# A change to a kernel

A Trainium2 kernel in raw Bass. Each change is traced through the code before it is run; then its result is given, and at the end why.

## The inputs

From the reference program:

~~~python
kernel_name = 'mk_xattn_seq_d1_seqx_r4_1e631f'
~~~

The reference program's inputs, by name, type and shape:

~~~text
x: float32 [32, 256, 256]
ctx_768: float32 [32, 256, 192]
L0_xattn_ln1_g: float32 [256]
L0_xattn_ln1_b: float32 [256]
L0_xattn_ln2_g: float32 [256]
L0_xattn_ln2_b: float32 [256]
L0_xattn_ln3_g: float32 [256]
L0_xattn_ln3_b: float32 [256]
L0_xattn_sa_wq: float32 [256, 1024]
L0_xattn_sa_wk: float32 [256, 1024]
L0_xattn_sa_wv: float32 [256, 1024]
L0_xattn_sa_wo: float32 [1024, 256]
L0_xattn_sa_bo: float32 [256]
L0_xattn_ca_wq: float32 [256, 1024]
L0_xattn_ca_wk: float32 [192, 1024]
L0_xattn_ca_wv: float32 [192, 1024]
L0_xattn_ca_wo: float32 [1024, 256]
L0_xattn_ca_bo: float32 [256]
L0_xattn_ff_w1: float32 [256, 2048]
L0_xattn_ff_b1: float32 [2048]
L0_xattn_ff_w2: float32 [1024, 256]
L0_xattn_ff_b2: float32 [256]
~~~

## The kernel

This version passes the check below. Parts that the changes do not touch are left out, as marked.

~~~python
from contextlib import ExitStack
from concourse import mybir
F32 = mybir.dt.float32
F32R = mybir.dt.float32r
ALU = mybir.AluOpType
ACT = mybir.ActivationFunctionType
AX_X = mybir.AxisListType.X
P = 128
D = 256
DK = D // P
S = 256
IT = S // P
H = 16
DH = 64
# ... lines 15 to 24 stand in the diff
DFF = 4 * D
FT = DFF // P
WCOLS = 2048
# ... lines 28 to 42 stand in the diff
            return self.total - self._size(DRAIN)
        return self.before_loop
# ... lines 45 to 76 stand in the diff
    if not (isinstance(value, int) and value <= 0):
        eng.wait_ge(sem, value)
def over_batches(eng, batches, iteration, unroll=1):
# ... lines 80 to 86 left out
def block_kernel(nc, x, ctx, ln1_g, ln1_b, ln2_g, ln2_b, ln3_g, ln3_b, sa_wq, sa_wk, sa_wv, sa_wo, sa_bo,
                 ca_wq, ca_wk, ca_wv, ca_wo, ca_bo, ff_w1, ff_b1, ff_w2, ff_b2, out):
    B = x.shape[0]
    DC = ctx.shape[2]
    stack = ExitStack()
    with stack:
        def sb(name, shape, dt=F32):
            return stack.enter_context(nc.sbuf_tensor(name, shape, dt))
        def psum(name, shape):
            return stack.enter_context(nc.psum_tensor(name, shape, F32))
        def sem(name):
            return stack.enter_context(nc.semaphore(name))
        x_sa = nc.dram_tensor("x_sa_dram", (B, S, D), F32).ap()
        x_ca = nc.dram_tensor("x_ca_dram", (B, S, D), F32).ap()
        s_ps = psum("s_ps", [P, 2, 2, IT * S])
        pt_ps = psum("pt_ps", [P, 2, 2 * S])
        unit_ps = psum("unit_ps", [P, 2, 2 * S])
# ... lines 104 to 111 stand in the diff
        neg_half = sb("neg_half", [P, IT])
        eps = sb("eps", [P, IT])
        x_ln = sb("x_ln", [P, IT, D])
        x_n = sb("x_n", [P, IT, D])
        ctx_in = sb("ctx_in", [P, IT, DK * P])
        x_res = sb("x_res", [P, IT, D])
        x_rb = sb("x_rb", [P, IT, D])
        x_out = sb("x_out", [P, IT, D])
        bn = sb("bn", [P, IT, 6])
# ... lines 121 to 135 stand in the diff
        a_lo = sb("a_lo", [P, PAIRS, S], F32R)
        gate = sb("gate", [P, 2, S])
        PARAMS = 16 * 8
        const_ready = sem("const_ready")
        ident_zero = sem("ident_zero")
        norm_ld = sem("norm_ld")
        param_ld = sem("param_ld")
# ... lines 143 to 145 left out
        class NormSemaphores:
            def __init__(self, name):
                self.x_ld = sem(f"{name}_x_ld")
                self.res_ld = sem(f"{name}_res_ld")
# ... lines 150 to 161 stand in the diff
                super().__init__(name)
                self.norm, self.x_in, self.x_to, self.weights, self.w0, self.before = norm, x_in, x_to, weights, w0, before
# ... lines 164 to 170 stand in the diff
                self.v_full = sem(f"{name}_v_full")
                self.s_full = sem(f"{name}_s_full")
                self.max_done = sem(f"{name}_max_done")
                self.exp_done = sem(f"{name}_exp_done")
                self.inv_done = sem(f"{name}_inv_done")
                self.norm_done = sem(f"{name}_norm_done")
                self.pt_full = sem(f"{name}_pt_full")
                self.pt_left = sem(f"{name}_pt_left")
                self.pt_right = sem(f"{name}_pt_right")
                self.o_full = sem(f"{name}_o_full")
                self.a_hi_done = sem(f"{name}_a_hi_done")
                self.wo_full = sem(f"{name}_wo_full")
                self.unit_done = sem(f"{name}_unit_done")
        class FeedForwardPass(NormSemaphores):
# ... lines 185 to 191 stand in the diff
                self.u_hi = sem(f"{name}_u_hi")
                self.u_lo = sem(f"{name}_u_lo")
                self.w2_full = sem(f"{name}_w2_full")
                self.y_done = sem(f"{name}_y_done")
        sa = AttentionPass("sa", 0, x, x_sa, False, [(sa_wq, SCALE), (sa_wk, 1.0), (sa_wv, 1.0), (sa_wo, 1.0)], 0, None)
        ca = AttentionPass("ca", 1, x_sa, x_ca, True, [(ca_wq, SCALE), (ca_wk, 1.0), (ca_wv, 1.0), (ca_wo, 1.0)], 4, sa)
        ff = FeedForwardPass("ff", 2, x_ca)
        passes = (sa, ca)
        after = {sa: ca, ca: ff}
        w1_v = ff_w1.rearrange("(k p) n -> p k n", p=P)
        staged = [(w, scale, slot) for ph in passes for slot, (w, scale) in enumerate(ph.weights)]
        staged += [(w1_v[:, 0, :], 1.0, 0), (w1_v[:, 1, :], 1.0, 1), (ff_w2, 1.0, 2)]
        assert DC - P == P // 2
        def w_pieces(n):
# ... lines 206 to 208 left out
            if w.shape[0] == DC:
                last = slice(DA, 2 * DA)
                return [(w[0:P, :], slice(0, P), slice(0, DA)), (w[P:, :], LEFT, last), (w[P:, :], RIGHT, last)]
# ... lines 212 to 225 stand in the diff
            return (ph, t + 1) if "nxt" in parts and not (parts == FILL and ph is not sa) else None
        def tiles(a):
            return a.rearrange("(i p) d -> p i d", p=P)
        def f32(a):
            return a.bitcast(F32)
        block = stack.enter_context(nc.Block())
        @block.sync
        def _(sp):
# ... lines 234 to 248 left out
            def attention(ph):
                def iteration(t, parts, _parity):
# ... lines 251 to 257 left out
                    if "prv" in parts:
                        sp.wait_ge(ph.unit_done, ph.units.through(t, ("wo", 1, 1), parts))
                        sp.dma_start(tiles(ph.x_to[t - 1]), x_out[:]).then_inc(ph.stored, 16)
                        sp.wait_ge(ph.stored, 16 * t)
                    if "cur" in parts:
                        at_least(sp, ph.xrb_done, t)
# ... lines 264 to 271 stand in the diff
                load_weight(n)
            load_norm(1, ln2_g, ln2_b, param_ld)
            load_norm(2, ln3_g, ln3_b, param_ld)
            sp.dma_start(b1_col[:], ff_b1.rearrange("(k p) -> p k", p=P),
                         allow_slow_non_contiguous=True).then_inc(param_ld, 16)
# ... lines 277 to 293 left out
        def _(pe):
            def three(a_hi, a_lo, b_hi, b_lo):
                return [(a_hi, b_hi), (a_hi, b_lo), (a_lo, b_hi)]
            def product(dst, terms, start=True, stop=True):
                for n, (a, b) in enumerate(terms):
                    last = nc.tensor.matmul(dst, a, b, start=start and n == 0, stop=stop and n == len(terms) - 1)
                return last
            def attention(ph):
# ... lines 302 to 308 stand in the diff
                        for n, (q, k) in enumerate(((qk_hi, qk_hi), (qk_hi, qk_lo), (qk_lo, qk_hi))):
                            for hd, part in enumerate((LEFT, RIGHT)):
                                last = nc.tensor.matmul(s_ps[:, m % 2, hd, it * S:(it + 1) * S], q[part, r, 0, rows],
                                                        k[part, r, 1, :], start=n == 0, stop=n == 2)
                    last.then_inc(ph.s_full, 1)
                def transpose_probs(t, m):
                    g = t * PAIRS + m
                    pe.wait_ge(ph.norm_done, g + 1)
                    at_least(pe, ph.pt_left, g)
                    at_least(pe, ph.pt_right, g)
                    for hd in range(2):
# ... lines 320 to 340 stand in the diff
                        m = unit[1]
                        if parts == FILL and m == 0:
                            pe.wait_ge(w_done, ph.w0 + 2)
                        cols = slice(m * P, (m + 1) * P)
                        product(bank[:, 0:S], projection(0, cols, 0, slice(0, S)))
# ... lines 346 to 352 stand in the diff
                                [term for m in range(half * HALF, (half + 1) * HALF)
# ... lines 354 to 366 stand in the diff
                        if parts == FILL and jt == 0:
                            pe.wait_ge(w_done, ph.w0 + 3)
                        rows = slice(jt * P, (jt + 1) * P)
                        cols = slice(c * HALF * P, (c + 1) * HALF * P)
                        product(bank, [(h, w) for w, h in projection(2, cols, ph.kv, rows)]).then_inc(ph.v_full, 1)
                    else:
# ... lines 373 to 378 left out
                        src = (x_n, ctx_in)[side]
                        for n, k in enumerate(chunks):
                            for it in range(IT):
                                last = nc.tensor.transpose(bank[:, n * S + it * P:n * S + (it + 1) * P],
                                                           src[:, it, k * P:(k + 1) * P], ident[:])
                        last.then_inc(ph.x_full, 1)
# ... lines 385 to 403 stand in the diff
                        pe.wait_ge(w_done, ph.w0 + 4)
                over_batches(pe, B, iteration)
# ... lines 406 to 419 left out
            def down(b, m):
# ... lines 421 to 423 left out
                for it, bank in enumerate((unit_ps[:, 0, :], unit_ps[:, 1, :])):
# ... lines 425 to 428 left out
                    if m == FT - 1:
                        last.then_inc(ff.w2_full, 1)
            def iteration(t, parts, parity):
                if parts == START:
                    pe.wait_ge(w_done, len(staged) - 1)
# ... lines 434 to 441 stand in the diff
                                                           x_n[:, it, k * P:(k + 1) * P], ident[:])
                        last.then_inc(ff.x_full, 1)
# ... lines 444 to 451 left out
        def _(act):
            def split_weight(n):
                act.wait_ge(stage_ld[n % STAGES], 16 * sum(len(w_pieces(k)) for k in range(n % STAGES, n + 1, STAGES)))
                _, scale, slot = staged[n]
                nc.scalar.activation(w_hi[:, slot, :], w_stage[:, n % STAGES, :], ACT.Copy, scale=scale).then_inc(w_hi_done, 1)
            def attention(ph):
                def split_probs(t, m):
                    act.wait_ge(ph.pt_full, t * PAIRS + m + 1)
                    nc.scalar.copy(pT[:, m % 2, 0, :], pt_ps[:, 0, :]).then_inc(ph.pt_left, 1)
# ... lines 461 to 469 stand in the diff
                    bank = unit_ps[:, ph.units.bank(unit, parts), :]
                    if unit[0] == "qk":
                        act.wait_ge(ph.qk_full, b * PAIRS + unit[1] + 1)
# ... lines 473 to 512 stand in the diff
            act.wait_ge(param_ld, PARAMS)
            def gelu(t, m):
                g = t * FT + m
                act.wait_ge(ff.p_full, g + 1)
                at_least(act, ff.hid_done, g - 1)
                nc.scalar.activation(gate[:, m % 2, :], s_ps[:, m % 4 // 2, m % 2, S:2 * S], ACT.Gelu,
                                     bias=b1_col[:, FT + m:FT + m + 1]).then_inc(ff.gate_done, 1)
# ... lines 520 to 522 left out
            def iteration(t, parts, parity):
                for m in range(FT):
                    if "cur" in parts:
                        gelu(t, m)
                        if m:
# ... lines 528 to 538 stand in the diff
            def split_weight(n):
                dve.wait_ge(w_hi_done, n + 1)
                _, scale, slot = staged[n]
                nc.vector.scalar_tensor_tensor(w_lo[:, slot, :], w_stage[:, n % STAGES, :], scale, f32(w_hi[:, slot, :]),
                                               ALU.mult, ALU.subtract).then_inc(w_done, 1)
            def norm_statistics(ph, b):
                dve.wait_ge(ph.x_ld, 16 * (b + 1))
# ... lines 546 to 580 stand in the diff
                    if unit[0] == "qk":
                        r = unit[1] % RING
                        dve.wait_ge(ph.qk_hi, b * PAIRS + unit[1] + 1)
# ... lines 584 to 592 stand in the diff
                        op = nc.vector.tensor_copy(v_f[:, jt, c * PAIRS:(c + 1) * PAIRS, :], bank.rearrange("p (h d) -> p h d", d=DH))
# ... lines 594 to 601 stand in the diff
                            op = nc.vector.tensor_tensor(dst[rows, side, k, :], bank[rows, n * S:(n + 1) * S],
                                                         f32(hT_hi[rows, side, k, :]), ALU.subtract)
                    else:
                        _, half, it = unit
                        dve.wait_ge(ph.wo_full, 4 * b + 2 * half + it + 1)
                        if half == 0:
                            dve.wait_ge(ph.xrb_done, b + 1)
                            op = nc.vector.tensor_tensor(x_out[:, it, :], bank[:, 0:D], x_rb[:, it, :], ALU.add)
                        else:
                            dve.wait_ge(ph.unit_done, ph.units.through(t, ("wo", 0, it), parts))
# ... lines 612 to 652 stand in the diff
            def gated(t, m):
                g = t * FT + m
                dve.wait_ge(ff.gate_done, g + 1)
# ... lines 656 to 658 left out
            def iteration(t, parts, parity):
                for m in range(FT):
# ... lines 661 to 667 left out
                    if m == 1 and "prv" in parts:
                        dve.wait_ge(ff.xrb_done, t)
                        for it, bank in enumerate((unit_ps[:, 0, :], unit_ps[:, 1, :])):
                            dve.wait_ge(ff.w2_full, IT * (t - 1) + it + 1)
                            nc.vector.tensor_tensor(x_out[:, it, :], bank[:, 0:D], x_rb[:, it, :], ALU.add).then_inc(ff.y_done, 1)
                    if m == 2 and nxt:
# ... lines 674 to 685 stand in the diff
            nc.gpsimd.memset(neg_half[:], -0.5).then_inc(const_ready, 1)
            nc.gpsimd.memset(eps[:], EPS).then_inc(const_ready, 1)
            nc.gpsimd.memset(ident[:], 0.0).then_inc(ident_zero, 1)
# ... lines 689 to 697 left out
            def residual(ph, b, bias):
                pool.wait_ge(ph.res_ld, 16 * (b + 1))
                nc.gpsimd.tensor_tensor(x_rb[:], x_res[:], out_bias[:, bias:bias + 1, :].broadcast_to([P, IT, D]),
                                        ALU.add).then_inc(ph.xrb_done, 1)
# ... lines 702 to 720 stand in the diff
            def hidden_lo(t, m):
                pool.wait_ge(ff.u_hi, t * FT + m + 1)
                nc.gpsimd.tensor_tensor(a_lo[:, m, :], hid[:, m % 2, :], f32(a_hi[:, m, :]), ALU.subtract).then_inc(ff.u_lo, 1)
# ... lines 724 to 751 left out
~~~

## The check

Each version is built for the chip and then run in the instruction-level simulator with its race detector on. The run must end, and the outputs must be finite and agree with the reference within bounds. A version can fail by a data race, a semaphore race, a deadlock, NaN or inf, wrong values, a read of memory that it has not written, or a refusal by the build. The simulator fills memory that was never written with NaN and refuses most reads of bytes that still belong to an earlier tile.

## Change 1, to the kernel above

~~~diff
--- before.py
+++ after.py
@@ -15,10 +15,8 @@
 DA = H * DH
 PAIRS = H // 2
 HALF = PAIRS // 2
-LEAD = 2
+STEPS = PAIRS // 2
 RING = 4
-T_LAG, O_LAG = 2, 3
-X_STEP = PAIRS - LEAD
 STAGES = 4
 EPS = 1e-5
 SCALE = DH ** -0.5
@@ -28,15 +26,15 @@
 FILL, START, STEADY, LAST, DRAIN = ("nxt",), ("cur", "nxt"), ("prv", "cur", "nxt"), ("prv", "cur"), ("prv",)
 LEFT, RIGHT = slice(0, DH), slice(DH, 2 * DH)
 class Units:
-    def __init__(self, x_units, batches):
-        self.order = [unit for m in range(PAIRS) for unit in units_of(m, x_units)]
+    def __init__(self, batches):
+        self.order = [unit for n in range(STEPS) for group in units_of(n) for unit in group]
         self.batches = batches
         self.before_loop = self._size(FILL) + self._size(START)
         self.total = self.before_loop + (batches - 2) * len(self.order) + self._size(LAST) + self._size(DRAIN)
         assert len(self.order) % 2 == 0
     def _size(self, parts):
         return sum(part in parts for _, part in self.order)
-    def _ahead(self, t, parts):
+    def _ahead(self, parts):
         if parts in (FILL, START):
             return self._size(FILL) if parts == START else 0
         if parts == DRAIN:
@@ -45,32 +43,28 @@
     def _place(self, unit, parts):
         return [u for u, part in self.order if part in parts].index(unit)
     def through(self, t, unit, parts):
-        n = self._ahead(t, parts) + self._place(unit, parts) + 1
+        n = self._ahead(parts) + self._place(unit, parts) + 1
         return (t - 1) * len(self.order) + n if parts in (STEADY, LAST) else n
     def ahead(self, t, parts):
-        n = self._ahead(t, parts)
+        n = self._ahead(parts)
         return (t - 1) * len(self.order) + n if parts in (STEADY, LAST) else n
-    def through_qk(self, t, m, parts):
-        if m >= LEAD:
-            return self.through(t, ("qk", m), parts)
+    def through_qk(self, t, n, parts):
+        if n:
+            return self.through(t, ("qk", 2 * n + 1), parts)
         before = [u for u, part in self.order if part in (FILL if parts == START else STEADY)]
-        return self.ahead(t, parts) - (len(before) - before.index(("qk", m)) - 1)
+        return self.ahead(t, parts) - (len(before) - before.index(("qk", 1)) - 1)
     def bank(self, unit, parts):
-        return (self._ahead(None, parts) + self._place(unit, parts)) % 2
-def units_of(m, x_units):
-    other = [(("v", 0, 1), "cur"), (("wo", 0, 0), "prv"), (("wo", 0, 1), "prv"), (("v", 1, 0), "cur"),
-             (("v", 1, 1), "cur"), (("wo", 1, 0), "prv"), (("wo", 1, 1), "prv"), (("v", 0, 0), "nxt")][m]
-    qk = (("qk", m + LEAD), "cur") if m < PAIRS - LEAD else (("qk", m + LEAD - PAIRS), "nxt")
-    o = (("o", m - O_LAG), "cur") if m >= O_LAG else (("o", m - O_LAG + PAIRS), "prv")
-    return [(("x", i), "nxt") for i in range(x_units if m == X_STEP else 0)] + [other, qk, o]
-def units_around(m, x_units, in_x_step):
-    ahead, before = in_x_step if m == X_STEP else (0, 3) if m == X_STEP - 1 else (0, 2)
-    units = units_of(m, x_units)
-    return units[:ahead], units[ahead:ahead + before], units[ahead + before:]
-def pair_behind(t, m, lag, parts):
-    if m >= lag:
-        return (t, m - lag) if "cur" in parts else None
-    return (t - 1, m - lag + PAIRS) if "prv" in parts else None
+        return (self._ahead(parts) + self._place(unit, parts)) % 2
+def units_of(n):
+    return (([(("qk", 2), "cur")], [(("qk", 3), "cur"), (("wo", 0, 0), "prv")], [(("wo", 0, 1), "prv"), (("o", 3), "prv")]),
+           ([(("qk", 4), "cur")], [(("qk", 5), "cur"), (("v", 1, 0), "cur")], [(("v", 1, 1), "cur"), (("o", 0), "cur")]),
+           ([(("qk", 6), "cur")], [(("qk", 7), "cur"), (("wo", 1, 0), "prv"), (("x", 0), "nxt")],
+            [(("wo", 1, 1), "prv"), (("x", 1), "nxt"), (("o", 1), "cur")]),
+           ([(("qk", 0), "nxt")], [(("qk", 1), "nxt"), (("v", 0, 0), "nxt")], [(("v", 0, 1), "nxt"), (("o", 2), "cur")]))[n]
+def step_behind(t, n, parts):
+    if n:
+        return (t, n - 1) if "cur" in parts else None
+    return (t - 1, STEPS - 1) if "prv" in parts else None
 def batch_of(t, part):
     return t - 1 if part == "prv" else t if part == "cur" else t + 1
 def at_least(eng, sem, value):
@@ -104,8 +98,8 @@
         w_hi = sb("w_hi", [P, 4, WCOLS], F32R)
         w_lo = sb("w_lo", [P, 4, WCOLS], F32R)
         w_stage = sb("w_stage", [P, STAGES, WCOLS])
-        ln_gain = sb("ln_gain", [P, 3, D])
-        ln_bias = sb("ln_bias", [P, 3, D])
+        ln_gain = sb("ln_gain", [P, 3, DK])
+        ln_bias = sb("ln_bias", [P, 3, DK])
         b1_col = sb("b1_col", [P, 2 * FT])
         out_bias = sb("out_bias", [P, 3, D])
         ident = sb("ident", [P, P])
@@ -121,15 +115,16 @@
         mean_var = sb("mean_var", [P, IT, 2])
         var_eps = sb("var_eps", [P, IT])
         rstd = sb("rstd", [P, IT])
+        hT = sb("hT", [P, DK, S])
         hT_hi = sb("hT_hi", [P, 2, DK, S], F32R)
         hT_lo = sb("hT_lo", [P, 2, DK, S], F32R)
         qk_hi = sb("qk_hi", [P, RING, 2, S], F32R)
         qk_lo = sb("qk_lo", [P, RING, 2, S], F32R)
         v_f = sb("v_f", [P, IT, H, DH])
-        probs = sb("probs", [P, 2, 2 * IT, S])
-        neg_max = sb("neg_max", [P, 2, 2 * IT])
-        row_sum = sb("row_sum", [P, 2, 2 * IT])
-        row_inv = sb("row_inv", [P, 2, 2 * IT])
+        probs = sb("probs", [P, RING, 2 * IT, S])
+        neg_max = sb("neg_max", [P, RING, 2 * IT])
+        row_sum = sb("row_sum", [P, RING, 2 * IT])
+        row_inv = sb("row_inv", [P, RING, 2 * IT])
         pT = sb("pT", [P, 2, 2, 2 * S])
         hid = sb("hid", [P, 2, S])
         a_hi = sb("a_hi", [P, PAIRS, S], F32R)
@@ -150,12 +145,12 @@
                 self.stored = sem(f"{name}_stored")
                 self.bn_done = sem(f"{name}_bn_done")
                 self.stats_done = sem(f"{name}_stats_done")
-                self.scaled = sem(f"{name}_scaled")
                 self.eps_done = sem(f"{name}_eps_done")
                 self.rstd_ready = sem(f"{name}_rstd_ready")
                 self.ln_done = sem(f"{name}_ln_done")
                 self.x_full = sem(f"{name}_x_full")
                 self.x_hi = sem(f"{name}_x_hi")
+                self.x_lo = sem(f"{name}_x_lo")
                 self.xrb_done = sem(f"{name}_xrb_done")
         class AttentionPass(NormSemaphores):
             def __init__(self, name, norm, x_in, x_to, has_ctx, weights, w0, before):
@@ -164,7 +159,8 @@
                 self.has_ctx = has_ctx
                 self.kv = 1 if has_ctx else 0
                 self.x_parts = [(0, range(DK)), (1, range(DK))] if has_ctx else [(0, range(k, k + 1)) for k in range(DK)]
-                self.units = Units(len(self.x_parts), B)
+                self.h_parts = sum(side == 0 for side, _ in self.x_parts)
+                self.units = Units(B)
                 self.ctx_ld = sem(f"{name}_ctx_ld")
                 self.qk_full = sem(f"{name}_qk_full")
                 self.qk_hi = sem(f"{name}_qk_hi")
@@ -185,7 +181,7 @@
             def __init__(self, name, norm, x_in):
                 super().__init__(name)
                 self.norm, self.x_in, self.has_ctx = norm, x_in, False
-                self.x_lo = sem(f"{name}_x_lo")
+                self.h_done = sem(f"{name}_h_done")
                 self.p_full = sem(f"{name}_p_full")
                 self.gate_done = sem(f"{name}_gate_done")
                 self.hid_done = sem(f"{name}_hid_done")
@@ -212,14 +208,11 @@
             return [(w.rearrange("(k p) n -> p k n", p=P), slice(0, P), slice(0, WCOLS))]
         def weights_after(ph):
             return range(ph.w0 + 4, min(ph.w0 + 8, len(staged)))
-        def splits(ph, m, parts):
-            place = {(FILL, X_STEP): [2], (START, 1): [3]}
-            if not ph.before:
-                place |= {(FILL, X_STEP - 1): [0], (FILL, X_STEP): [1, 2]}
-            return [ph.w0 + n for n in place.get((parts, m), [])]
-        def splits_after(ph, m, parts):
-            place = {(DRAIN, 0): 0, (DRAIN, O_LAG): 1}.get((parts, m))
-            return [] if place is None else [weights_after(ph)[place]]
+        def splits(ph, n, parts):
+            place = {(START, 1): [3]} if ph.before else {(FILL, 2): [0, 1], (FILL, 3): [2], (START, 1): [3]}
+            return [ph.w0 + k for k in place.get((parts, n), [])]
+        def splits_after(ph, n, parts):
+            return [weights_after(ph)[n]] if parts == DRAIN and n < 3 else []
         def next_norm(ph, t, parts):
             if parts == LAST and ph in after:
                 return after[ph], 0
@@ -264,8 +257,8 @@
                         sp.dma_start(x_res[:], tiles(ph.x_in[t])).then_inc(ph.res_ld, 16)
                 over_batches(sp, B, iteration)
             def load_norm(i, g, b, landed):
-                sp.dma_start(ln_gain[:, i, :], g.unsqueeze(0).broadcast_to([P, D])).then_inc(landed, 16)
-                sp.dma_start(ln_bias[:, i, :], b.unsqueeze(0).broadcast_to([P, D])).then_inc(landed, 16)
+                sp.dma_start(ln_gain[:, i, :], g.rearrange("(k p) -> p k", p=P), allow_slow_non_contiguous=True).then_inc(landed, 16)
+                sp.dma_start(ln_bias[:, i, :], b.rearrange("(k p) -> p k", p=P), allow_slow_non_contiguous=True).then_inc(landed, 16)
             load_inputs(sa, 0)
             load_norm(0, ln1_g, ln1_b, norm_ld)
             for n in range(4):
@@ -302,7 +295,8 @@
                 def scores(t, m, parts):
                     g = t * PAIRS + m
                     r = m % RING
-                    pe.wait_ge(ph.unit_done, ph.units.through_qk(t, m, parts))
+                    if m % 2 == 0:
+                        pe.wait_ge(ph.unit_done, ph.units.through_qk(t, m // 2, parts))
                     at_least(pe, ph.exp_done, g - 1)
                     for it in range(IT):
                         rows = slice(it * P, (it + 1) * P)
@@ -320,21 +314,23 @@
                         for jt in range(IT):
                             for it in range(IT):
                                 last = nc.tensor.transpose(pt_ps[:, hd, jt * S + it * P:jt * S + (it + 1) * P],
-                                                           probs[:, m % 2, hd * IT + it, jt * P:(jt + 1) * P], ident[:])
+                                                           probs[:, m % RING, hd * IT + it, jt * P:(jt + 1) * P], ident[:])
                     last.then_inc(ph.pt_full, 1)
                 def projection(slot, cols, side, tokens):
                     terms = []
                     for k in range(DK):
                         w = slice(k * DA + cols.start, k * DA + cols.stop)
                         if side == 1 and k == DK - 1:
-                            terms += [(w_hi[:, slot, w], hT_hi[:, side, k, tokens]), (w_lo[LEFT, slot, w], hT_hi[LEFT, side, k, tokens])]
+                            terms += [(w_hi[:, slot, w], hT_hi[:, side, k, tokens]), (w_lo[:, slot, w], hT_hi[:, side, k, tokens])]
                         else:
                             terms += three(w_hi[:, slot, w], w_lo[:, slot, w], hT_hi[:, side, k, tokens], hT_lo[:, side, k, tokens])
                     return terms
                 def run_unit(t, parts, unit, part):
                     b = batch_of(t, part)
                     if unit[0] in ("qk", "v") and part == "nxt":
-                        pe.wait_ge(ph.unit_done, ph.units.through(t, ("x", len(ph.x_parts) - 1), parts))
+                        pe.wait_ge(ph.x_lo, ph.h_parts * (b + 1))
+                        if ph.has_ctx:
+                            pe.wait_ge(ph.unit_done, ph.units.through(t, ("x", 1), parts))
                     bank = unit_ps[:, ph.units.bank(unit, parts), :]
                     at_least(pe, ph.unit_done, ph.units.through(t, unit, parts) - 2)
                     if unit[0] == "qk":
@@ -346,7 +342,7 @@
                         product(bank[:, S:2 * S], projection(1, cols, ph.kv, slice(0, S))).then_inc(ph.qk_full, 1)
                     elif unit[0] == "wo":
                         _, half, it = unit
-                        heads_done = ph.units.through(t, ("o", PAIRS - 1), parts) if half else ph.units.ahead(t, parts)
+                        heads_done = ph.units.through(t, ("o", STEPS - 1), parts) if half else ph.units.ahead(t, parts)
                         pe.wait_ge(ph.unit_done, heads_done)
                         rows = slice(it * P, (it + 1) * P)
                         product(bank[:, 0:D],
@@ -354,13 +350,15 @@
                                  for term in three(a_hi[:, m, rows], a_lo[:, m, rows], w_hi[:, 3, m * D:(m + 1) * D],
                                                    w_lo[:, 3, m * D:(m + 1) * D])]).then_inc(ph.wo_full, 1)
                     elif unit[0] == "o":
-                        m = unit[1]
-                        pe.wait_ge(ph.pt_left, b * PAIRS + m + 1)
-                        pe.wait_ge(ph.pt_right, b * PAIRS + m + 1)
-                        for jt in range(IT):
-                            for hd, part in enumerate((LEFT, RIGHT)):
-                                last = nc.tensor.matmul(bank[part, 0:S], v_f[:, jt, 2 * m + hd, :],
-                                                        pT[:, m % 2, hd, jt * S:(jt + 1) * S], start=jt == 0, stop=jt == IT - 1)
+                        n = unit[1]
+                        pe.wait_ge(ph.pt_left, b * PAIRS + 2 * n + 2)
+                        pe.wait_ge(ph.pt_right, b * PAIRS + 2 * n + 2)
+                        for m in (2 * n, 2 * n + 1):
+                            cols = slice(m % 2 * S, (m % 2 + 1) * S)
+                            for jt in range(IT):
+                                for hd, part in enumerate((LEFT, RIGHT)):
+                                    last = nc.tensor.matmul(bank[part, cols], v_f[:, jt, 2 * m + hd, :],
+                                                            pT[:, m % 2, hd, jt * S:(jt + 1) * S], start=jt == 0, stop=jt == IT - 1)
                         last.then_inc(ph.o_full, 1)
                     elif unit[0] == "v":
                         _, c, jt = unit
@@ -385,19 +383,23 @@
                 def iteration(t, parts, _parity):
                     if parts == FILL and ph.before:
                         pe.wait_ge(ph.before.unit_done, ph.before.units.total)
-                    for m in range(PAIRS):
-                        ahead, before, behind = units_around(m, len(ph.x_parts), in_x_step=(1, 2))
-                        for unit in ahead:
+                    for n in range(STEPS):
+                        first, between, after_both = units_of(n)
+                        if "cur" in parts:
+                            scores(t, 2 * n, parts)
+                            scores(t, 2 * n + 1, parts)
+                        for unit in first:
                             if unit[1] in parts:
                                 run_unit(t, parts, *unit)
-                        if "cur" in parts:
-                            scores(t, m, parts)
-                        for unit in before:
+                        behind = step_behind(t, n, parts)
+                        if behind:
+                            transpose_probs(behind[0], 2 * behind[1])
+                        for unit in between:
                             if unit[1] in parts:
                                 run_unit(t, parts, *unit)
-                        if pair := pair_behind(t, m, T_LAG, parts):
-                            transpose_probs(*pair)
-                        for unit in behind:
+                        if behind:
+                            transpose_probs(behind[0], 2 * behind[1] + 1)
+                        for unit in after_both:
                             if unit[1] in parts:
                                 run_unit(t, parts, *unit)
                     if parts == START:
@@ -434,8 +436,9 @@
                 for m in range(FT):
                     if "cur" in parts:
                         hidden(t, m, parity)
-                    if m == FT - 2 and "nxt" in parts:
+                    if m == FT - 3 and "nxt" in parts:
                         pe.wait_ge(ff.ln_done, t + 2)
+                        at_least(pe, ff.h_done, t + 1)
                         for k in range(DK):
                             for it in range(IT):
                                 last = nc.tensor.transpose(pt_ps[:, 0, k * S + it * P:k * S + (it + 1) * P],
@@ -461,9 +464,9 @@
                 def exponentials(t, m):
                     act.wait_ge(ph.max_done, t * PAIRS + m + 1)
                     for r in range(2 * IT):
-                        op = nc.scalar.activation(probs[:, m % 2, r, :], s_ps[:, m % 2, r // IT, r % IT * S:(r % IT + 1) * S],
-                                                  ACT.Exp, bias=neg_max[:, m % 2, r:r + 1],
-                                                  accum_out=row_sum[:, m % 2, r:r + 1])
+                        op = nc.scalar.activation(probs[:, m % RING, r, :], s_ps[:, m % 2, r // IT, r % IT * S:(r % IT + 1) * S],
+                                                  ACT.Exp, bias=neg_max[:, m % RING, r:r + 1],
+                                                  accum_out=row_sum[:, m % RING, r:r + 1])
                     op.then_inc(ph.exp_done, 1)
                 def split_unit(t, parts, unit, part):
                     b = batch_of(t, part)
@@ -473,40 +476,48 @@
                         nc.scalar.copy(qk_hi[:, unit[1] % RING, :, :],
                                        bank.rearrange("p (a s) -> p a s", a=2)).then_inc(ph.qk_hi, 1)
                     elif unit[0] == "o":
-                        act.wait_ge(ph.o_full, b * PAIRS + unit[1] + 1)
-                        nc.scalar.copy(a_hi[:, unit[1], :], bank[:, 0:S]).then_inc(ph.a_hi_done, 1)
+                        n = unit[1]
+                        act.wait_ge(ph.o_full, b * STEPS + n + 1)
+                        nc.scalar.copy(a_hi[:, 2 * n:2 * n + 2, :], bank.rearrange("p (m s) -> p m s", s=S)).then_inc(ph.a_hi_done, 1)
                     elif unit[0] == "x":
                         i = unit[1]
                         side, chunks = ph.x_parts[i]
-                        act.wait_ge(ph.x_full, len(ph.x_parts) * b + i + 1)
-                        nc.scalar.copy(hT_hi[:, side, chunks.start:chunks.stop, :],
-                                       bank[:, 0:len(chunks) * S].rearrange("p (k s) -> p k s", s=S)).then_inc(ph.x_hi, 1)
+                        if side == 1:
+                            act.wait_ge(ph.x_full, len(ph.x_parts) * b + i + 1)
+                            src = bank[:, 0:len(chunks) * S].rearrange("p (k s) -> p k s", s=S)
+                        else:
+                            act.wait_ge(ph.unit_done, ph.units.through(t, unit, parts))
+                            src = hT[:, chunks.start:chunks.stop, :]
+                        nc.scalar.copy(hT_hi[:, side, chunks.start:chunks.stop, :], src).then_inc(ph.x_hi, 1)
                 def iteration(t, parts, _parity):
-                    for m in range(PAIRS):
-                        ahead, before, behind = units_around(m, len(ph.x_parts), in_x_step=(2, 1))
-                        for i, unit in enumerate(ahead):
+                    for n in range(STEPS):
+                        first, between, after_both = units_of(n)
+                        if "cur" in parts:
+                            exponentials(t, 2 * n)
+                        for unit in first:
                             if unit[1] in parts:
                                 split_unit(t, parts, *unit)
-                            if i == 0 and (pair := pair_behind(t, m - 1, T_LAG, parts)):
-                                split_probs(*pair)
-                        if pair := pair_behind(t, m, 1, parts):
-                            exponentials(*pair)
-                        for i, unit in enumerate(before):
+                        behind = step_behind(t, n, parts)
+                        if behind:
+                            split_probs(behind[0], 2 * behind[1])
+                        if between[0][1] in parts:
+                            split_unit(t, parts, *between[0])
+                        if "cur" in parts:
+                            exponentials(t, 2 * n + 1)
+                        for unit in between[1:]:
                             if unit[1] in parts:
                                 split_unit(t, parts, *unit)
-                        if m != X_STEP - 1 and (pair := pair_behind(t, m, T_LAG, parts)):
-                            split_probs(*pair)
-                        for n in splits(ph, m, parts):
-                            if n == ph.w0 + 3 and ph.before:
-                                act.wait_ge(ph.before.unit_done, ph.before.units.total)
-                            split_weight(n)
-                        for unit in behind:
+                        if behind:
+                            split_probs(behind[0], 2 * behind[1] + 1)
+                        for k in splits(ph, n, parts):
+                            split_weight(k)
+                        for unit in after_both:
                             if unit[1] in parts:
                                 split_unit(t, parts, *unit)
-                        for n in splits_after(ph, m, parts):
-                            if m == 0:
+                        for k in splits_after(ph, n, parts):
+                            if n == 0:
                                 act.wait_ge(ph.unit_done, ph.units.through(B - 1, ("qk", PAIRS - 1), LAST))
-                            split_weight(n)
+                            split_weight(k)
                 over_batches(act, B, iteration)
             for ph in passes:
                 attention(ph)
@@ -528,11 +539,9 @@
                             hidden_hi(t, m - 1)
                         if m == FT - 1:
                             hidden_hi(t, m)
-                    if m == FT - 2 and "nxt" in parts:
-                        act.wait_ge(ff.x_full, t + 2)
-                        nc.scalar.copy(hT_hi[:, 1 - parity, :, :], pt_ps[:, 0, :].rearrange("p (k s) -> p k s", s=S)).then_inc(ff.x_hi, 1)
-                        if parts == FILL:
-                            split_weight(len(staged) - 1)
+                    if m == FT - 3 and "nxt" in parts:
+                        act.wait_ge(ff.h_done, t + 2)
+                        nc.scalar.copy(hT_hi[:, 1 - parity, :, :], hT[:]).then_inc(ff.x_hi, 1)
             over_batches(act, B, iteration, unroll=2)
         @block.vector
         def _(dve):
@@ -546,35 +555,38 @@
                 for it in range(IT):
                     op = nc.vector.bn_stats(bn[:, it, :], x_ln[:, it, :])
                 op.then_inc(ph.bn_done, 1)
-            def norm_moments(ph, b, first=False):
+            def norm_moments(ph, b):
                 for it in range(IT):
                     op = nc.vector.bn_aggr(mean_var[:, it, :], bn[:, it, :])
                 op.then_inc(ph.stats_done, 1)
-                if first:
-                    dve.wait_ge(norm_ld, 16 * 2)
+            def normalise(ph, b):
                 dve.wait_ge(ph.stats_done, b + 1)
-                for it in range(IT):
-                    op = nc.vector.scalar_tensor_tensor(x_n[:, it, :], x_ln[:, it, :], mean_var[:, it, 0:1], ln_gain[:, ph.norm, :],
-                                                        ALU.subtract, ALU.mult)
-                op.then_inc(ph.scaled, 1)
-            def normalise(ph, b):
-                dve.wait_ge(ph.scaled, b + 1)
                 dve.wait_ge(ph.rstd_ready, b + 1)
                 for it in range(IT):
-                    op = nc.vector.scalar_tensor_tensor(x_n[:, it, :], x_n[:, it, :], rstd[:, it:it + 1], ln_bias[:, ph.norm, :],
-                                                        ALU.mult, ALU.add)
+                    op = nc.vector.tensor_scalar(x_n[:, it, :], x_ln[:, it, :], mean_var[:, it, 0:1], rstd[:, it:it + 1],
+                                                 ALU.subtract, ALU.mult)
                 op.then_inc(ph.ln_done, 1)
+            def scale_shift(ph, k, src):
+                return nc.vector.tensor_scalar(hT[:, k, :], src, ln_gain[:, ph.norm, k:k + 1], ln_bias[:, ph.norm, k:k + 1],
+                                               ALU.mult, ALU.add)
             def attention(ph):
                 def maxima(t, m):
                     dve.wait_ge(ph.s_full, t * PAIRS + m + 1)
-                    nc.vector.tensor_reduce(neg_max[:, m % 2, :], s_ps[:, m % 2, :, :].rearrange("p h (i j) -> p (h i) j", j=S),
+                    nc.vector.tensor_reduce(neg_max[:, m % RING, :], s_ps[:, m % 2, :, :].rearrange("p h (i j) -> p (h i) j", j=S),
                                             AX_X, ALU.max, negate=True).then_inc(ph.max_done, 1)
                 def invert_sums(t, m):
                     dve.wait_ge(ph.exp_done, t * PAIRS + m + 1)
-                    nc.vector.reciprocal(row_inv[:, m % 2, :], row_sum[:, m % 2, :]).then_inc(ph.inv_done, 1)
+                    nc.vector.reciprocal(row_inv[:, m % RING, :], row_sum[:, m % RING, :]).then_inc(ph.inv_done, 1)
                 def split_probs(t, m):
                     dve.wait_ge(ph.pt_full, t * PAIRS + m + 1)
                     nc.vector.tensor_copy(pT[:, m % 2, 1, :], pt_ps[:, 1, :]).then_inc(ph.pt_right, 1)
+                def remainders(b):
+                    for i, (side, chunks) in enumerate(ph.x_parts):
+                        if side == 0:
+                            k = slice(chunks.start, chunks.stop)
+                            dve.wait_ge(ph.x_hi, len(ph.x_parts) * b + i + 1)
+                            nc.vector.tensor_tensor(hT_lo[:, 0, k, :], hT[:, k, :], f32(hT_hi[:, 0, k, :]),
+                                                    ALU.subtract).then_inc(ph.x_lo, 1)
                 def finish_unit(t, parts, unit, part):
                     b = batch_of(t, part)
                     bank = unit_ps[:, ph.units.bank(unit, parts), :]
@@ -584,9 +596,10 @@
                         op = nc.vector.tensor_tensor(qk_lo[:, r, :, :], bank.rearrange("p (a s) -> p a s", a=2),
                                                      f32(qk_hi[:, r, :, :]), ALU.subtract)
                     elif unit[0] == "o":
-                        g = b * PAIRS + unit[1]
-                        dve.wait_ge(ph.a_hi_done, g + 1)
-                        op = nc.vector.tensor_tensor(a_lo[:, unit[1], :], bank[:, 0:S], f32(a_hi[:, unit[1], :]), ALU.subtract)
+                        n = unit[1]
+                        dve.wait_ge(ph.a_hi_done, b * STEPS + n + 1)
+                        op = nc.vector.tensor_tensor(a_lo[:, 2 * n:2 * n + 2, :], bank.rearrange("p (m s) -> p m s", s=S),
+                                                     f32(a_hi[:, 2 * n:2 * n + 2, :]), ALU.subtract)
                     elif unit[0] == "v":
                         _, c, jt = unit
                         dve.wait_ge(ph.v_full, 4 * b + 2 * c + jt + 1)
@@ -594,8 +607,14 @@
                     elif unit[0] == "x":
                         i = unit[1]
                         side, chunks = ph.x_parts[i]
-                        dve.wait_ge(ph.x_hi, len(ph.x_parts) * b + i + 1)
+                        if side == 1:
+                            dve.wait_ge(ph.x_hi, len(ph.x_parts) * b + i + 1)
+                        else:
+                            dve.wait_ge(ph.x_full, len(ph.x_parts) * b + i + 1)
                         for n, k in enumerate(chunks):
+                            if side == 0:
+                                op = scale_shift(ph, k, bank[:, n * S:(n + 1) * S])
+                                continue
                             half = side == 1 and k == DK - 1
                             rows = RIGHT if half else slice(0, P)
                             dst = hT_hi if half else hT_lo
@@ -612,41 +631,48 @@
                             op = nc.vector.tensor_tensor(x_out[:, it, :], bank[:, 0:D], x_out[:, it, :], ALU.add)
                     op.then_inc(ph.unit_done, 1)
                 def iteration(t, parts, _parity):
+                    if parts == FILL and not ph.before:
+                        dve.wait_ge(norm_ld, 16 * 2)
                     if parts == START and not ph.before:
                         dve.wait_ge(param_ld, PARAMS)
                     norm = next_norm(ph, t, parts)
-                    for m in range(PAIRS):
-                        ahead, before, behind = units_around(m, len(ph.x_parts), in_x_step=(2, 1))
-                        for i, unit in enumerate(ahead):
-                            if unit[1] in parts:
-                                finish_unit(t, parts, *unit)
-                            if i == 0 and (pair := pair_behind(t, m - 1, T_LAG, parts)):
-                                split_probs(*pair)
-                        if m == 2 and norm:
+                    for n in range(STEPS):
+                        first, between, after_both = units_of(n)
+                        if n == 1 and norm:
                             dve.wait_ge(norm[0].bn_done, norm[1] + 1)
                         if "cur" in parts:
-                            maxima(t, m)
-                        if pair := pair_behind(t, m, 1, parts):
-                            invert_sums(*pair)
-                        for i, unit in enumerate(before):
+                            maxima(t, 2 * n)
+                            maxima(t, 2 * n + 1)
+                        if n == 1 and norm:
+                            norm_moments(*norm)
+                        for unit in first:
                             if unit[1] in parts:
                                 finish_unit(t, parts, *unit)
-                            if i == 0 and norm:
-                                if m == 1:
-                                    norm_statistics(*norm)
-                                if m == 2:
-                                    norm_moments(*norm, first=parts == FILL)
-                                if m == X_STEP - 1:
-                                    normalise(*norm)
-                        if m != X_STEP - 1 and (pair := pair_behind(t, m, T_LAG, parts)):
-                            split_probs(*pair)
-                        for n in splits(ph, m, parts):
-                            split_weight(n)
-                        for unit in behind:
+                        behind = step_behind(t, n, parts)
+                        if behind:
+                            split_probs(behind[0], 2 * behind[1])
+                        if "cur" in parts:
+                            invert_sums(t, 2 * n)
+                        for unit in between:
                             if unit[1] in parts:
                                 finish_unit(t, parts, *unit)
-                        for n in splits_after(ph, m, parts):
-                            split_weight(n)
+                        if "cur" in parts:
+                            invert_sums(t, 2 * n + 1)
+                        if behind:
+                            split_probs(behind[0], 2 * behind[1] + 1)
+                        for k in splits(ph, n, parts):
+                            split_weight(k)
+                        if n == 0 and norm:
+                            norm_statistics(*norm)
+                        if n == 1 and norm:
+                            normalise(*norm)
+                        for unit in after_both:
+                            if unit[1] in parts:
+                                finish_unit(t, parts, *unit)
+                                if unit[0][0] == "x":
+                                    remainders(t + 1)
+                        for k in splits_after(ph, n, parts):
+                            split_weight(k)
                 over_batches(dve, B, iteration)
             for ph in passes:
                 attention(ph)
@@ -674,12 +700,15 @@
                         norm_statistics(ff, t + 1)
                     if m == 4 and nxt:
                         normalise(ff, t + 1)
+                    if m == FT - 3 and "nxt" in parts:
+                        dve.wait_ge(ff.x_full, t + 2)
+                        for k in range(DK):
+                            op = scale_shift(ff, k, pt_ps[:, 0, k * S:(k + 1) * S])
+                        op.then_inc(ff.h_done, 1)
                     if m == FT - 2 and "nxt" in parts:
                         dve.wait_ge(ff.x_hi, t + 2)
-                        nc.vector.tensor_tensor(hT_lo[:, 1 - parity, :, :], pt_ps[:, 0, :].rearrange("p (k s) -> p k s", s=S),
-                                                f32(hT_hi[:, 1 - parity, :, :]), ALU.subtract).then_inc(ff.x_lo, 1)
-                        if parts == FILL:
-                            split_weight(len(staged) - 1)
+                        nc.vector.tensor_tensor(hT_lo[:, 1 - parity, :, :], hT[:], f32(hT_hi[:, 1 - parity, :, :]),
+                                                ALU.subtract).then_inc(ff.x_lo, 1)
             over_batches(dve, B, iteration, unroll=2)
         @block.gpsimd
         def _(pool):
@@ -702,19 +731,21 @@
             def attention(ph):
                 def normalise(t, m):
                     pool.wait_ge(ph.inv_done, t * PAIRS + m + 1)
-                    nc.gpsimd.tensor_tensor(probs[:, m % 2, :, :], probs[:, m % 2, :, :],
-                                            row_inv[:, m % 2, :].unsqueeze(2).broadcast_to([P, 2 * IT, S]),
+                    nc.gpsimd.tensor_tensor(probs[:, m % RING, :, :], probs[:, m % RING, :, :],
+                                            row_inv[:, m % RING, :].unsqueeze(2).broadcast_to([P, 2 * IT, S]),
                                             ALU.mult).then_inc(ph.norm_done, 1)
                 def iteration(t, parts, _parity):
-                    for m in range(PAIRS):
-                        if pair := pair_behind(t, m, 1, parts):
-                            normalise(*pair)
-                        if m == 0 and parts == START and not ph.before:
-                            pool.wait_ge(param_ld, PARAMS)
-                        if m == 0 and "prv" in parts:
+                    norm = next_norm(ph, t, parts)
+                    if parts == START and not ph.before:
+                        pool.wait_ge(param_ld, PARAMS)
+                    for n in range(STEPS):
+                        if "prv" in parts and n == 0:
                             residual(ph, t - 1, ph.norm)
-                        if m == 2 and (norm := next_norm(ph, t, parts)):
+                        if n == 1 and norm:
                             deviation(*norm)
+                        if "cur" in parts:
+                            normalise(t, 2 * n)
+                            normalise(t, 2 * n + 1)
                 over_batches(pool, B, iteration)
             for ph in passes:
                 attention(ph)
~~~

### Trace

**Step 1. The diff, hunk by hunk.**
- Constants: `STEPS = PAIRS // 2` = 4 replaces the lags.
- `Units` and `units_of(n)`: four steps in three groups. `o` covers two pairs, and `through_qk` goes by step.
- `ln_gain`, `ln_bias` become `[P, 3, DK]`. `hT` is new. `probs`, `neg_max`, `row_sum`, `row_inv` take RING = 4 slots.
- Semaphores: `scaled` goes, `x_lo` moves to the norm class, `h_done` is new.
- `splits` and `splits_after`: new places for the weight splits.
- `load_norm`: gain and bias laid out by feature on partitions.
- PE: scores, transposes, projection with full `w_lo`, paired `o`, `x_lo` waits, new loop.
- ACT: side 0 copies from `hT`, paired `o`, new loop; the wait on `ph.before.unit_done` ahead of the fourth weight goes.
- DVE: `normalise` in one op, `scale_shift`, `remainders`, new loop. FF: transposes at FT-3, an `h_done` chain.
- Pool: two `normalise` calls per step.

**Step 2. Unit counts and banks.** Steady order is 5 + 5 + 7 + 5 = 22 units, which is even, so the assertion holds. FILL has x0, x1, qk0, qk1, v00, v01 = 6; START has 17; LAST 16; DRAIN 5. `before_loop` = 23. Bank parity in STEADY is (23 + place) % 2, unchanged from trip to trip because 22 is even. `through_qk` for n = 0 in START takes FILL's list: qk1 is at index 3, so 6 - (6 - 3 - 1) = 4, qk1's place counted from one. These indices agree.

**Step 3. Space and operands.** `probs` grows from 8 to 16 KiB per partition, `hT` adds 2 KiB, and gain and bias shrink by about 6 KiB. The large buffers (96 KiB of weights and staging, about 95 KiB of others) sum to about 190 KiB against roughly 208 KiB usable. PSUM stays at 4 + 2 + 2 banks. `tensor_scalar` in `scale_shift` has one PSUM input and two fp32 `[P, 1]` scalars, which the Trainium skill's VectorE page allows when the two scalars share a dtype. Nothing here is refused.

**Step 4. Does full `w_lo` in `projection` break the context's last chunk?** `w_pieces` loads `w[P:, :]` into both LEFT and RIGHT of that chunk, and `split_weight` writes `w_lo[:, slot, :]` on all partitions. `hT_hi` RIGHT holds the remainder. The extra term is w_lo times h_lo, a tiny correction that belongs to the exact product. The values stay right.

**Step 5. Who writes `hT`, and who still reads it?** DVE writes it in unit x after `x_full`; ACT reads it after `unit_done` through that unit; `remainders` waits `x_hi` before its subtraction and increments `x_lo`. In sa, x0 is in `between` and x1 in `after_both`, and only the latter loop calls `remainders`, so `x_lo` grows by 2 a batch, matching `h_parts * (b + 1)`. The next overwrite follows `remainders` on the same queue, and `remainders` had waited for ACT's reads. Against ACT's reads this is closed by `dve.wait_ge(ph.x_hi, len(ph.x_parts) * b + i + 1)`.

**Step 6. Does the removed ACT wait expose slot 3?** In ca, weight 7 is split at START, n = 1. By then ACT has waited on ca's `unit_done` for x0 in FILL, which follows PE's `pe.wait_ge(ph.before.unit_done, ph.before.units.total)`. The order holds transitively.

**Step 7. Weight splits against their consumers in sa FILL, by hand.** For sa, `ph.before` is None, so the table is `{(FILL, 2): [0, 1], (FILL, 3): [2], (START, 1): [3]}`. `w_done` rises only in DVE's `split_weight`, by 1 each, in the printed code.

Step n = 2 on DVE: x0 is finished (`unit_done` 1), then weights 0 and 1 are split after ACT's `w_hi_done` 1 and 2. `w_done` = 2. Then come x1 and `remainders(0)`. ACT copies x0 before its two splits, so nothing sticks here.

Step n = 3 on PE: qk0 meets `pe.wait_ge(w_done, ph.w0 + 2)`, value 2, and runs. qk1 runs. v(0, 0) has jt = 0 in FILL and meets `pe.wait_ge(w_done, ph.w0 + 3)`, value 3.

Step n = 3 on DVE: `first` is qk0, finished. `between` is `[(("qk", 1), "nxt"), (("v", 0, 0), "nxt")]`, and both belong to FILL. qk1 is finished. Then v(0, 0): `dve.wait_ge(ph.v_full, 4 * b + 2 * c + jt + 1)` with b = 0 asks for 1. Only afterwards does the loop reach `for k in splits(ph, n, parts): split_weight(k)` with k = 2.

**Step 8. Can anything break that circle?** `v_full` reaches 1 only through PE's v(0, 0), which waits for `w_done` ≥ 3. The third `w_done` increment is DVE's split of weight 2, queued behind the wait on `v_full`. ACT does split weight 2's high half in step 3 once qk1 is copied, so `w_hi_done` reaches 3, but that does not raise `w_done`. The Trainium skill's PSUM page gives VectorE a strict FIFO queue, so the later split cannot overtake the blocked wait. Pool does not touch `w_done`. PE waits on DVE and DVE waits on PE from the first fill onward, whatever B is.

**Step 9. The same question in ca.** `splits_after(sa)` puts weights 4, 5 and 6 into DRAIN n = 0, 1, 2, so `w_done` is 7 before ca's FILL and its wait for `ph.w0 + 3` = 7 is met. The circle exists only in sa, which runs first.

**Step 10. Is something else met earlier?** In FILL, `norm_ld` is waited for before gain is read; statistics run at n = 0; moments, Pool's `deviation` and `normalise` run at n = 1. DVE waits `bn_done`, `stats_done` and `rstd_ready` before the corresponding reads. PE's qk0 waits for `x_lo` = 2, which `remainders(0)` supplies. No uninitialised read or unordered access shows up before v(0, 0). The left-out loading lines on SP are not needed for this conclusion, since no load raises `w_done`.

**Step 11. Weighing.** The pair and bank bookkeeping, the `hT` chain and the FF move hold up where traced. One fault is certain on every schedule: sa's third weight is split after DVE has already waited for a product that needs it. The forecast is a hang in the first fill, PE at `w_done` ≥ 3 and DVE at `v_full` ≥ 1, before any output is stored.

Verdict before the run: it deadlocks (chance of passing: 3 in 100).

### Result

The version deadlocked.

~~~text
DeadlockException: Deadlock detected!
simulate(): machine quiescent with 43 timeline(s) still parked — deadlock:
  core 0 I-304: parked on SemWait { wait: SyncWait { sync_type: semaphore, id: 109, ant_name: Some("w_done"), wait_mode: sem_ge_imm, wait_value: Some(3), wait_reg: None }, receive_overhead_ns: 29 }
  core 0 I-3811: parked on SemWait { wait: SyncWait { sync_type: semaphore, id: 127, ant_name: Some("sa_max_done"), wait_mode: sem_ge_imm, wait_value: Some(1), wait_reg: None }, receive_overhead_ns: 8 }
[cut]
~~~

## Trying a fix

Steps 7 and 8 found this: `I-304`, parked on `w_done` at 3, is PE before sa's first v product. `I-3811`, at `sa_max_done` 1, is ACT, starved downstream. The rest is cut. Weight 2 must be split before DVE waits for that product; step 2 of FILL supplies it.

~~~diff
--- before.py
+++ after.py
@@ -210,5 +210,5 @@
             return range(ph.w0 + 4, min(ph.w0 + 8, len(staged)))
         def splits(ph, n, parts):
-            place = {(START, 1): [3]} if ph.before else {(FILL, 2): [0, 1], (FILL, 3): [2], (START, 1): [3]}
+            place = {(START, 1): [3]} if ph.before else {(FILL, 2): [0, 1, 2], (START, 1): [3]}
             return [ph.w0 + k for k in place.get((parts, n), [])]
         def splits_after(ph, n, parts):
~~~

ACT and DVE both read this table, so each splits weights 0, 1 and 2 between x0 and x1. `w_done` reaches 3 before DVE waits on any product of the next step. No split there waits for PE, and stage slots 0 to 3 are loaded up front. Space and counts stay as they were. The START, STEADY and DRAIN orders close when followed by hand; what remains is a hidden race or a left-out wait in the rearranged passes. Chance of passing: 84 in 100.

The patched version passed the check.

The run confirms that moving weight 2 to `(FILL, 2)` ends the deadlock, and that no hidden race or left-out wait failed the check; the patched version was not run on a chip. The patch cures the fault. It gives up the split's place beside qk0 and qk1: on ACT and DVE, x1 and `remainders(0)` now queue behind a third split. ca's table is unchanged, and the printed code shows no second place to mend.

## Why change 1 failed

Code order decides the case, with the PSUM page's rule that VectorE's queue is strict FIFO: a split cannot supply a product when DVE's own wait for that product stands ahead of the split in its queue. In the kernel before the change, `(FILL, X_STEP): [1, 2]` split weight 2 at m = 6, before v(0, 0) at m = 7. A chip would hang too, since real semaphores and a FIFO queue form the circle; not run.

The trace in hindsight. The forecast was right. Steps 7 and 8 decided it: they put `w_done` at 2, PE's demand at 3, and DVE's third split behind its own `v_full` wait. DVE's wait on `v_full`, named in step 11, is not in the shown part of the message, so it rests on the code. Step 9's claim that ca is free of the circle could not be tested by the failing run; the patched version leaves ca's table as it was and passes, which bears it out. The trace named no second fault, and the patched version met none.

To carry over. When units and weight splits are regrouped across engine queues, list for each wait, such as those on `w_done`, the instruction that supplies it, and check that the supplying engine does not first wait, directly or through another engine, on work that stands behind that wait, the first fill included.
